# A change to a kernel

A Trainium2 kernel in Tile. Each change is traced through the code before it is run; then its result is given, and at the end why.

## The inputs

From the reference program:

~~~python
kernel_name = 'mk_prb_d2_jaxref_r8_9703f1'
~~~

The reference program's inputs, by name, type and shape:

~~~text
L0_attn_x: float32 [4, 256, 512]
L0_attn_Wq_d: float32 [512, 12]
L0_attn_bq_d: float32 [12]
L0_attn_W_qk: float32 [12, 128]
L0_attn_b_qk: float32 [128]
L0_attn_Wkv_d: float32 [512, 4]
L0_attn_bkv_d: float32 [4]
L0_attn_Wv_u: float32 [4, 512]
L0_attn_bv_u: float32 [512]
L0_attn_Wo: float32 [512, 512]
L0_attn_bo: float32 [512]
L0_ffn_W_gate: float16 [1792, 512]
L0_ffn_W_up: float16 [1792, 512]
L0_ffn_W_down: float16 [512, 1792]
L1_attn_in_proj_w: float32 [512, 2048]
L1_attn_conv_w: float32 [1024, 4]
L1_attn_conv_b: float32 [1024]
L1_attn_x_proj_w: float32 [64, 1024]
L1_attn_dt_proj_w: float32 [1024, 32]
L1_attn_dt_bias: float32 [1024]
L1_attn_A_log: float32 [1024, 16]
L1_attn_D_param: float32 [1024]
L1_attn_out_proj_w: float32 [512, 1024]
L1_attn_dt_ln_w: float32 [32]
L1_attn_B_ln_w: float32 [16]
L1_attn_C_ln_w: float32 [16]
L1_ffn_base_W: float32 [512, 512]
L1_ffn_router_W: float32 [8, 512]
L1_ffn_lora_A: float32 [8, 512, 16]
L1_ffn_lora_B: float32 [8, 16, 512]
~~~

## The kernel

This version passes the check below. Parts that the changes do not touch are left out, as marked.

~~~python
from contextlib import ExitStack
import concourse.bass as bass
import concourse.tile as tile
from concourse import mybir
from concourse._compat import with_exitstack
F16 = mybir.dt.float16
F32 = mybir.dt.float32
F32R = mybir.dt.float32r
AF = mybir.ActivationFunctionType
ALU = mybir.AluOpType
AX = mybir.AxisListType
PSUM = bass.MemoryType.PSUM
DRAM = bass.MemoryType.DRAM
P = 128
B, S, D = 4, 256, 512
T = B * S
NTB = T // P
HC = D // P
NH, KVL, QL = 32, 4, 12
M = 1792
MC = M // P
DIN, NST, KC, RK = 1024, 16, 4, 32
DC = DIN // P
NE, LR = 8, 16
NG = 4
NB = P // NG
LN_EPS = 1e-5
RMS_EPS = 1e-6
C_ID, C_REP, C_MK, C_MQ, C_REV, C_BLK, C_END = 0, 128, 256, 260, 264, 280, 344
V_CW, V_CB, V_DB, V_AL, V_D, V_END = 0, 4, 5, 6, 22, 23
# ... lines 31 to 55 left out
):
    nc = tc.nc
    mm = nc.tensor.matmul
    ctx.enter_context(tc.manual_schedule())
    keep = ctx.enter_context(tc.tile_pool(name="keep", bufs=1))
    x = keep.tile([P, NTB, D], F32, name="x")
    cst = keep.tile([P, C_END], F32, name="cst")
    def load_block(tb, eng):
        eng.dma_start(x[:, tb, :], x_d[tb * P : (tb + 1) * P, :])
# ... lines 65 to 71 left out
    eps = keep.tile([P, 3], F32, name="eps")
# ... lines 73 to 76 left out
    psmm = ctx.enter_context(tc.tile_pool(name="psmm", bufs=3, space=PSUM))
    ps0 = ExitStack()
    pssc = ps0.enter_context(tc.tile_pool(name="pssc", bufs=2, space=PSUM))
    psav = ps0.enter_context(tc.tile_pool(name="psav", bufs=1, space=PSUM))
    pre = ctx.enter_context(tc.tile_pool(name="pre", bufs=1, side="right"))
    att = ExitStack()
    ap1 = att.enter_context(tc.tile_pool(name="att", bufs=1, side="right"))
    wlat = ap1.tile([P, HC, 40], F32, name="wlat")
    nc.sync.dma_start(wlat[:, :, 0:32], wlat_d[:, :, 0:32])
    nc.sync.dma_start(wlat[:, :, 32:40], wlat_d[:, :, QL : QL + 8])
    wqk = ap1.tile([QL, 1 + 2 * P], F32, name="wqk")
    nc.sync.dma_start(wqk, wqk_d)
    blat = ap1.tile([P, 3], F32, name="blat")
    nc.sync.dma_start(blat, blat_d)
    mat = l0.enter_context(tc.tile_pool(name="mat", bufs=1))
    m_att = mat.tile([P, 2, D], F32, name="m_att")
    live = {}
    fold = ExitStack()
    make = fold.enter_context(tc.tile_pool(name="fold", bufs=1))
    bo = mat.tile([1, D + P], F32, name="bo")
    idh = ident.rearrange("p (g h r) -> p g h r", g=4, h=4)
    zq = make.tile([P, 4, 4 + P], F32, name="zq")
    nc.gpsimd.memset(zq, 0.0)
    zs = make.tile([40, P], F32, name="zs")
    nc.gpsimd.memset(zs, 0.0)
    zz = make.tile([40, S], F32, name="zz")
    nc.gpsimd.memset(zz, 0.0)
    selq = ap1.tile([P, 4, 4 + P], F32R, name="selq")
    selk = ap1.tile([40, P], F32R, name="selk")
    ks = ap1.tile([40, S], F32R, name="ks")
    mask = ap1.tile([P, 8], F32, name="mask")
    bhalf = ap1.tile([P, 2], F32, name="bhalf")
    zk = ap1.tile([P, NTB, 56], F32, name="zk")
    nc.gpsimd.memset(zk, 0.0)
    mpl2 = []
    for i in range(2):
        t = ap1.tile([P, 2, 4, 32], F32, name=f"mpl{i}")
# ... lines 114 to 134 left out
    def masks():
        nc.vector.tensor_reduce(
            mask, ident.rearrange("p (h r) -> p r h", h=4)[:, 16:24, :], AX.X, ALU.add
        )
        nc.vector.tensor_scalar_mul(mask, mask, -1.0)
        nc.vector.tensor_scalar_mul(bhalf, blat[:, 0:2], 1.0 / KVL**0.5)
    def fold_load():
        live["wvt"] = ffn.tile([P, 4, P], F32, tag="g", name="wvt", bufs=2)
        nc.sync.dma_start(live["wvt"], wvt_d)
        live["wo"] = ap1.tile([P, 4, D], F32, tag="pe", name="wo", bufs=2)
        nc.sync.dma_start(live["wo"], wo_d)
        nc.sync.dma_start(bo, bo_d)
    def fold_att(hf):
        wvt, wo = live["wvt"], live["wo"]
        pm = psmm.tile([P, D], F32, tag="mm", name="pm")
        for c in range(2):
            mm(pm, lhsT=wvt[:, 2 * hf + c, :], rhs=wo[:, 2 * hf + c, :],
               start=(c == 0), stop=(c == 1 and hf == 1))
        if hf == 0:
            mm(pm, lhsT=bo[:, D : D + P], rhs=bo[:, 0:D], start=False, stop=True)
        nc.scalar.copy(m_att[:, hf, :], pm)
    tok = {}
    def ln_begin(th):
        tok[th] = (
            ap1.tile([P, HC, 512], F32, tag="pe", name="xnT", bufs=2),
            tuple(ffn.tile([P, HC, 512], F32R, tag=f"x{n}", name=f"x{n}") for n in ("hi", "lo")),
            ap1.tile([P, 4, 2], F32, tag="ln_mv", name="mv"),
            ap1.tile([P, 4], F32, tag="ln_rs", name="rs"),
        )
    def ln_stats(th, i):
        mv = tok[th][2]
        st = ap1.tile([P, 6], F32, tag="ln_st", name="st", bufs=2)
        nc.vector.bn_stats(st, x[:, 4 * th + i, :])
        nc.vector.bn_aggr(mv[:, i, :], st)
    def ln_root(th, i, n):
        mv, rs = tok[th][2:]
        nc.scalar.activation(rs[:, i : i + n], mv[:, i : i + n, 1], AF.Sqrt, bias=eps[:, 0:1])
    def ln_scale(th, i, n):
        mv, rs = tok[th][2:]
        if th == 0 or i == 0:
            m = n if th == 0 else 4
            nc.vector.reciprocal(rs[:, i : i + m], rs[:, i : i + m])
        for k in range(i, i + n):
            xn = ap1.tile([P, D], F32, tag="ln_xn", name="xn", bufs=2)
            nc.vector.tensor_scalar(
                xn, x[:, 4 * th + k, :], mv[:, k, 0:1], rs[:, k : k + 1], ALU.subtract, ALU.mult
            )
            tok[th, k] = xn
    def ln_scale_act(th, i, n):
        mv, rs = tok[th][2:]
        sh = ap1.tile([P, 4], F32, tag="ln_sh", name="sh")
        nc.vector.scalar_tensor_tensor(
            sh[:, 0:n], mv[:, i : i + n, 0], -1.0, rs[:, i : i + n], ALU.mult, ALU.mult
        )
        for k in range(i, i + n):
            xn = ap1.tile([P, D], F32, tag="ln_xn", name="xn", bufs=2)
            nc.scalar.activation(xn, x[:, 4 * th + k, :], AF.Identity, bias=sh[:, k - i : k - i + 1],
                                 scale=rs[:, k : k + 1])
            tok[th, k] = xn
    def ln_turn(th, i):
        xnT, (hi, lo) = tok[th][:2]
        pt = psmm.tile([P, HC, P], F32, tag="mm", name="pt")
        for hc in range(HC):
            nc.tensor.transpose(pt[:, hc, :], tok[th, i][:, hc * P : (hc + 1) * P], ident)
        w = slice(i * P, (i + 1) * P)
        nc.scalar.copy(hi[:, :, w], pt)
        nc.scalar.copy(xnT[:, :, w], pt)
        tok[th, i] = pt
    def ln_rest(th, i):
        hi, lo = tok[th][1]
        w = slice(i * P, (i + 1) * P)
        nc.vector.tensor_tensor(lo[:, :, w], tok[th, i], hi[:, :, w].bitcast(F32), ALU.subtract)
    xns, first_ln = {}, {}
    def pre_stats(i):
        if i == 0:
            first_ln["mv"] = ap1.tile([P, 4, 2], F32, tag="ln_mv", name="mv")
            first_ln["rs"] = ap1.tile([P, 4], F32, tag="ln_rs", name="rs")
        st = ap1.tile([P, 6], F32, tag="ln_st", name="st", bufs=2)
        nc.vector.bn_stats(st, x[:, i, :])
        nc.vector.bn_aggr(first_ln["mv"][:, i, :], st)
    def pre_scale():
        mv, rs = first_ln["mv"], first_ln["rs"]
        nc.scalar.activation(rs[:, 0:2], mv[:, 0:2, 1], AF.Sqrt, bias=eps[:, 0:1])
        nc.vector.reciprocal(rs[:, 0:2], rs[:, 0:2])
        nc.vector.scalar_tensor_tensor(
            rs[:, 2:4], mv[:, 0:2, 0], -1.0, rs[:, 0:2], ALU.mult, ALU.mult
        )
        for i in range(2):
            first_ln[i] = ap1.tile([P, D], F32, tag="ln_xn", name="xn", bufs=2)
            nc.scalar.activation(first_ln[i], x[:, i, :], AF.Identity, bias=rs[:, 2 + i : 3 + i],
                                 scale=rs[:, i : i + 1])
        nc.scalar.preload_act_table_set("exp_and_others")
    def pre_turn(i):
        if i == 0:
            xns[0] = pre.tile([P, HC, S], F32, tag="xn1T", name="xn1T")
        pt = psmm.tile([P, HC, P], F32, tag="mm", name="pt")
        for hc in range(HC):
            nc.tensor.transpose(pt[:, hc, :], first_ln[i][:, hc * P : (hc + 1) * P], ident)
        nc.scalar.copy(xns[0][:, :, i * P : (i + 1) * P], pt)
    qs, kms = {}, {}
    def latents(b):
        xnT = tok[b // 2][0][:, :, b % 2 * S : (b % 2 + 1) * S]
        pl = psmm.tile([P, 2, S], F32, tag="mm", name="pl")
# ... lines 238 to 240 left out
        kT = ap1.tile([8, S], F32, tag="kT", name="kT")
        nc.scalar.activation(kT, pl[32:40, 0, :], AF.Identity, bias=blat[32:40, 2:3])
        nc.scalar.copy(ks[0:8, :], kT)
        cq = ap1.tile([P, 512], F32, tag="rd", name="cq")[:QL, 0:S]
# ... lines 245 to 248 left out
        kms[b] = ap1.tile([P, S], F32R, tag="km", name="km", bufs=2)
        p = psmm.tile([P, S], F32, tag="mm", name="pkm")
        mm(p, lhsT=selk, rhs=ks, start=True, stop=True)
        nc.scalar.copy(kms[b], p)
        yield
        pq = psmm.tile([P, 2, S], F32, tag="mm", name="pq")
        q8 = ap1.tile([P, 2, S], F32, tag="q8", name="q8")
# ... lines 256 to 258 left out
        for hf in range(2):
            nc.scalar.activation(q8[:, hf, :], pq[:, hf, :], AF.Identity,
                                 bias=bhalf[:, hf : hf + 1], scale=1.0 / KVL**0.5)
        part = [ap1.tile([P, 2, S], F32R, tag=f"q{n}", name=f"q{n}") for n in ("hi", "lo")]
        nc.scalar.copy(part[0], q8)
        yield
        nc.vector.tensor_tensor(part[1], q8, part[0].bitcast(F32), ALU.subtract)
        pz = psmm.tile([P, 2, P], F32, tag="mm", name="pz")
        for i in range(2):
            mm(pz[:, i, :], lhsT=kT[:, i * P : (i + 1) * P], rhs=ident[0:8, :], start=True, stop=True)
        nc.vector.tensor_copy(zk[:, 2 * b : 2 * b + 2, 24:32], pz[:, :, 0:8])
        yield
        qg = ap1.tile([P, 4, 2, S], F32R, tag="qg", name="qg", bufs=2)
        qs[b] = qg
        for gq in range(4):
            p = psmm.tile([P, 2, S], F32, tag="mm", name="pqg")
# ... lines 275 to 278 left out
            nc.scalar.copy(qg[:, gq], p)
            yield
    def rows(h):
        return slice(32 * h, 32 * h + 32)
    def scores_max(b, k, hp):
        gq, qb = k // 2, k % 2
        sc = pssc.tile([P, 2, 512], F32, tag="sc", name="sc")
        for hf in range(2):
            for i in range(2):
                w = rows(2 * hp + i)
                mm(sc[:, i, hf * S : (hf + 1) * S], lhsT=qs[b][w, gq, hf, qb * P : (qb + 1) * P],
                   rhs=kms[b][w], start=True, stop=True)
        nc.vector.tensor_reduce(
            mpl2[b % 2][:, qb, 2 * hp : 2 * hp + 2, 16 + 2 * gq : 18 + 2 * gq],
            sc.rearrange("p i (f k) -> p i f k", f=2), AX.X, ALU.max,
        )
    def put_max(b, gq):
        pm = psmm.tile([P, S], F32, tag="mm", name="pmT")
# ... lines 297 to 301 left out
        for hf in range(2):
            g = 2 * gq + hf
            q = qs[b][:, gq, hf, :]
            nc.vector.scalar_tensor_tensor(
                q, pm, mask[:, g : g + 1], q.bitcast(F32), ALU.mult, ALU.add
            )
    avs, pes = {}, {}
    def attend(b, k, t):
        c, h4 = k // 4, k % 4
        if t == 0:
            pes[b, k] = ap1.tile([P, 4, 512], F32, tag="pe", name="pe", bufs=2)
        sc = pssc.tile([P, 2, 512], F32, tag="sc", name="scT")
        for j in range(2):
            gq = 2 * t + j
            w = rows(gq ^ h4)
            mm(sc[:, j, :], lhsT=kms[b][w, c * P : (c + 1) * P], rhs=qs[b][w, gq],
               start=True, stop=True)
        nc.scalar.activation(pes[b, k][:, 2 * t : 2 * t + 2, :], sc, AF.Exp)
    def weigh(b, k):
        c, h4 = k // 4, k % 4
        if k == 0:
            avs[b] = psav.tile([P, 2, S], F32, tag="av", name="av")
        for gq in range(4):
            h = gq ^ h4
            mm(avs[b][32 * gq : 32 * gq + 32].rearrange("p a b -> p (a b)"),
               lhsT=zk[:, 2 * b + c, 24 - 8 * h : 56 - 8 * h], rhs=pes[b, k][:, gq, :],
               start=(c == 0 and h4 == 0), stop=(c == 1 and h4 == 3))
    def normalize(b):
        o8 = ffn.tile([P, 2, S], F32, tag="o8", name="o8")
        nc.scalar.copy(o8, avs[b])
        yield
        pd = psmm.tile([P, 2, S], F32, tag="mm", name="pden")
        mm(pd.rearrange("p a b -> p (a b)"), lhsT=rep, rhs=o8.rearrange("p a b -> p (a b)"),
           start=True, stop=True)
        rd = ffn.tile([P, 2, S], F32, tag="rd", name="rd")
        yield
        for i in range(4):
            w = slice(i * S // 4, (i + 1) * S // 4)
            nc.vector.reciprocal(rd[:, :, w], pd[:, :, w])
            nc.vector.tensor_tensor(
                o8ns[b // 2][:, :, b % 2 * S + i * S // 4 : b % 2 * S + (i + 1) * S // 4],
                o8[:, :, w], rd[:, :, w], ALU.mult,
            )
            yield
    o8ns, hids, wgus = {}, {}, {}
    NW = 2 * MC
    def load_w(i):
        if i < 2 * NW:
            t = ffn.tile([P, HC, P], F32R, tag="wgu", name="wgu", bufs=4)
            nc.gpsimd.dma_start(t, wgu_d[i % NW // 2, :, i % 2])
            wgus[i] = t
    def gate_up(th):
        hi, lo = hids[th]
        xs = tok[th][1]
        for m in range(MC):
            for k in range(2):
                i = th * NW + 2 * m + k
                load_w(i + 3)
                if th == 0 and k == 0 and m % 2 == 1:
                    nc.gpsimd.dma_start(wd[:, m - 1 : m + 1, :], wd_d[:, m - 1 : m + 1, :])
                ps = psmm.tile([P, 512], F32, tag="mm", name="pg" if k == 0 else "pu")
                for hc in range(HC):
# ... lines 364 to 366 left out
                    if hc < HC - 1:
                        yield
                if k == 0:
                    g = ffn.tile([P, 512], F32, tag="g", name="g", bufs=2)
                    nc.scalar.activation(g, ps, AF.Tanh, scale=0.5)
                    nc.vector.scalar_tensor_tensor(g, g, 1.0, ps, ALU.add, ALU.mult)
                else:
                    nc.vector.scalar_tensor_tensor(g, g, 0.5, ps, ALU.mult, ALU.mult)
                    nc.scalar.copy(hi[:, m, :], g)
                    nc.gpsimd.tensor_tensor(lo[:, m, :], g, hi[:, m, :].bitcast(F32), ALU.subtract)
                yield
    def down(th, i):
        tb = 4 * th + i
        po = psmm.tile([P, D], F32, tag="mm", name="po")
        for hf in range(2):
            mm(po, lhsT=o8ns[th][:, hf, i * P : (i + 1) * P], rhs=m_att[:, hf, :],
               start=(hf == 0), stop=False)
        yield
        for m in range(MC):
            for j in range(2):
                mm(po, lhsT=hids[th][j][:, m, i * P : (i + 1) * P], rhs=wd[:, m, :],
                   start=False, stop=(m == MC - 1 and j == 1))
            if m < MC - 1 or th:
                yield
        if tb < 5:
            nc.vector.tensor_tensor(x[:, tb, :], x[:, tb, :], po, ALU.add)
        else:
            live["last", tb] = po
        yield
    def add_last(tb):
        nc.vector.tensor_tensor(x[:, tb, :], x[:, tb, :], live.pop(("last", tb)), ALU.add)
    def go(gen, n=1000):
        for _ in range(n):
            if next(gen, 1) == 1:
                break
    def hidden(th):
        o8ns[th] = hid.tile([P, 2, 512], F32, tag="o8n", name="o8n")
        hids[th] = tuple(
            hid.tile([P, MC, 512], F32R, tag=f"h{n}", name=f"h{n}") for n in ("hi", "lo")
        )
    def attention(b, ff, after, step, side=()):
# ... lines 408 to 435 left out
    hid = l0.enter_context(tc.tile_pool(name="hid", bufs=1))
    ffs = ExitStack()
    ffn = ffs.enter_context(tc.tile_pool(name="ffn", bufs=1))
# ... lines 439 to 460 left out
    wd = hid.tile([P, MC, D], F32R, name="wd")
# ... lines 462 to 464 left out
    def maxima(b, pieces, second, side=()):
        side = dict(side)
        for k in range(8):
            for hp in range(2):
                scores_max(b, k, hp)
            for f, *args in side.get(k, ()):
                f(*args)
            go(ff, pieces[k])
            if k in (3, 5, 7):
                put_max(b, k // 2 - 1)
            go(second, 1)
        go(second)
# ... lines 477 to 482 left out
    attention(1, ff, False, 3, {
        0: [(next, norm), (ln_begin, 1)], 1: [(next, norm), (ln_stats, 1, 0)], 2: [(next, norm)],
        3: [(next, norm), (ln_stats, 1, 1)], 4: [(next, norm), (ln_stats, 1, 2)],
        5: [(next, norm), (ln_stats, 1, 3)], 7: [(ln_root, 1, 0, 4), (ln_scale, 1, 0, 2)],
    })
    go(ff, 1)
    weigh(1, 7)
    norm = normalize(1)
    next(norm)
    go(ff)
    ff = (0 for i in range(4) for _ in down(0, i))
    go(ff, 4)
    for n in (1, 2, 2):
        for _ in range(n):
            next(norm)
        go(ff, 3)
    for i in range(4):
# ... lines 500 to 517 left out
    norm = normalize(2)
    attention(3, ff, False, 5, {k: [(next, norm)] for k in range(6)})
    go(ff, 1)
    weigh(3, 7)
    att.close()
    we = ctx.enter_context(tc.tile_pool(name="we", bufs=1, side="right"))
    def weights(d, c0, eng=nc.sync):
        t = we.tile([P, 2, HC, P], F32, tag="w_in", name="w_in", bufs=3)
        eng.dma_start(t, d[:, c0 : c0 + 2])
        return t
    w_of = {("x", 0, 0): weights(inx_d, 0)}
    vec = we.tile([P, DC, V_END], F32, name="vec")
    nc.sync.dma_start(vec, vec_d)
    xpw = we.tile([P, DC, 64], F32, name="xpw")
    lnw = we.tile([64, 1], F32, name="lnw")
    dtw = we.tile([RK, DIN], F32, name="dtw")
    norm = normalize(3)
    next(norm)
    go(ff, 4)
    for _ in norm:
# ... lines 538 to 543 left out
    w1 = ctx.enter_context(tc.tile_pool(name="w1", bufs=1, side="right"))
    psx = ctx.enter_context(tc.tile_pool(name="psx", bufs=1, space=PSUM))
    psy = ctx.enter_context(tc.tile_pool(name="psy", bufs=1, space=PSUM))
    psb = ctx.enter_context(tc.tile_pool(name="psb", bufs=1, space=PSUM))
    scr = ctx.enter_context(tc.tile_pool(name="scr", bufs=4, space=DRAM))
    HALF = DC // 2
    NP = DC // 2
    NU = NST // NG
    PER = DC * NU
    xcs, nrms, dts, szs, crows = {}, {}, {}, {}, {}
    al = w1.tile([P, NG, DC, NST], F32, tag="u", name="al")
    def load_rest():
        for n in range(NG):
            for k in range(NG):
                nc.sync.dma_start(
                    al[n * NB : (n + 1) * NB, k],
                    vec_d[k * NB : (k + 1) * NB, :, V_AL : V_AL + NST],
                )
        nc.sync.dma_start(xpw, xp_d)
        nc.sync.dma_start(lnw, lnw_d)
        nc.sync.dma_start(dtw, dtw_d)
    aneg = w1.tile([P, DC, NG, NU], F32, name="aneg")
    stack = w1.tile([P, NB], F32, name="stack")
    bcsel = w1.tile([64, 2, NU, P], F32, name="bcsel")
    nc.vector.tensor_copy(
        bcsel.rearrange("p k g (n j) -> p (k g n) j", n=NG),
        ident[0:64, RK : RK + 2 * NST].unsqueeze(2).to_broadcast([64, 2 * NST, NB]),
    )
    nc.vector.tensor_reduce(stack, ident.rearrange("p (n j) -> p j n", n=NG), AX.X, ALU.add)
    dgs = w1.tile([P, DC, P], F32, name="dgs")
    pads = []
    for i in range(2):
        t = w1.tile([P, 2, KC - 1 + S], F32, name=f"pad{i}")
        nc.gpsimd.memset(t[:, :, 0 : KC - 1], 0.0)
        pads.append(t)
    decay = []
    made = {}
    early = mybir.DependencyInfo(mybir.DependencyClass.Sync, mybir.DependencyReason.DATA)
    def decay_tile(pool):
        t = pool.tile([P, NG, S], F32, name=f"decay{len(decay)}")
        nc.gpsimd.memset(t[:, :, 0:1], 0.0)
        decay.append(t)
    decay_tile(w1)
    ysum = psy.tile([P, S], F32, name="ysum")
    brow = [psb.tile([P, 2, S], F32, name=f"brow{i}") for i in range(2)]
    def odd(b):
        return act if b % 2 else w1
    def exp_set():
        nc.scalar.preload_act_table_set("natural_log_exp_and_others")
    def inv_root(out, v, e):
        nc.scalar.activation(out, v, AF.Ln, bias=e)
        nc.scalar.activation(out, out, AF.Exp, scale=-0.5)
    def norm_stats(b):
        mv = w1.tile([P, 2, 2], F32, tag="mv1", name="mv1", bufs=2)
        for i in range(2):
            st = w1.tile([P, 6], F32, tag="st1", name="st1", bufs=2)
            nc.vector.bn_stats(st, x[:, 2 * b + i, :])
            nc.vector.bn_aggr(mv[:, i, :], st)
        rs = w1.tile([P, 2], F32, tag="rsn", name="rsn", bufs=2)
        inv_root(rs, mv[:, :, 1], eps[:, 0:1])
        live["ln", b] = mv, rs
    def norm_scale(b):
        mv, rs = live["ln", b]
        sh = w1.tile([P, 2], F32, tag="sh1", name="sh1", bufs=2)
        nc.vector.scalar_tensor_tensor(sh, mv[:, :, 0], -1.0, rs, ALU.mult, ALU.mult)
        out = []
        for i in range(2):
            t = w1.tile([P, D], F32, tag="xnt", name="xnt", bufs=2)
            nc.scalar.activation(t, x[:, 2 * b + i, :], AF.Identity, bias=sh[:, i : i + 1],
                                 scale=rs[:, i : i + 1])
            out.append(t)
        live["xnt", b] = out
    def norm_turn(b, i):
        pt = psmm.tile([P, HC, P], F32, tag="mm", name="pt")
        for hc in range(HC):
            nc.tensor.transpose(pt[:, hc, :], live["xnt", b][i][:, hc * P : (hc + 1) * P], ident)
        live["pt", b, i] = pt
    act, late_w = None, {}
    def norm_copy(b, i):
        if i == 0:
            xns[b] = (act if b % 2 else pre).tile([P, HC, S], F32, tag="xn1T", name="xn1T")
        nc.scalar.copy(xns[b][:, :, i * P : (i + 1) * P], live["pt", b, i])
    def px_mm(b, p, i):
        if i == 0:
            live["px", b, p] = psmm.tile([P, 2, S], F32, tag="mm", name="px")
        w, px = w_of["x", b, p], live["px", b, p]
        for hc in range(HC):
            mm(px[:, i, :], lhsT=w[:, i, hc, :], rhs=xns[b][:, hc, :],
               start=(hc == 0), stop=(hc == HC - 1))
    both = ((1, 0), (1, 3), (2, 1), (2, 3), (3, 1), (3, 3))
    def conv_in(b, p):
        px = live["px", b, p]
        if p == 0:
            xcs[b] = (act if b % 3 else w1).tile([P, DC, S], F32, tag=f"xc{b % 3}", name="xc")
        nc.scalar.copy(pads[p % 2][:, :, KC - 1 :], px)
        v = [vec[:, 2 * p + i, :] for i in range(2)]
        if b:
            dg = live["dg"] = w1.tile([P, KC, P], F32, tag="dg", name="dg")
            for k in range(KC):
                nc.scalar.activation(dg[:, k, :], ident, AF.Identity, scale=v[0][:, V_CW + k : V_CW + k + 1])
        tp = live["tap"] = w1.tile([P, KC - 1, S], F32, tag="tap", name="tap")
        if (b, p) in both:
            tp = tp.rearrange("p k t -> p (k t)")
            for k in range(KC):
                nc.scalar.activation(tp[:, k * P : (k + 1) * P], ident, AF.Identity,
                                     scale=v[1][:, V_CW + k : V_CW + k + 1])
        else:
            nc.scalar.activation(xcs[b][:, 2 * p + 1, :], px[:, 1, :], AF.Identity,
                                 bias=v[1][:, V_CB : V_CB + 1], scale=v[1][:, V_CW + KC - 1 : V_CW + KC])
            for k in range(KC - 1):
                nc.scalar.activation(tp[:, k, :], pads[p % 2][:, 1, k : k + S], AF.Identity,
                                     scale=v[1][:, V_CW + k : V_CW + k + 1])
        if b == 0:
            nc.scalar.activation(px[:, 0, :], px[:, 0, :], AF.Identity, bias=v[0][:, V_CB : V_CB + 1],
                                 scale=v[0][:, V_CW + KC - 1 : V_CW + KC])
    def conv_taps(b, p):
        px, c = live["px", b, p], 2 * p
        if b == 0:
            for k in range(KC - 1):
                nc.vector.scalar_tensor_tensor(
                    px[:, 0, :] if k < KC - 2 else xcs[b][:, c, :], pads[p % 2][:, 0, k : k + S],
                    vec[:, c, V_CW + k : V_CW + k + 1], px[:, 0, :], ALU.mult, ALU.add,
                )
        else:
# ... lines 668 to 674 left out
        if (b, p) not in both:
            xc = xcs[b][:, c + 1, :]
            for k in range(KC - 1):
                nc.gpsimd.tensor_tensor(xc, xc, live["tap"][:, k, :], ALU.add)
    def conv_out(b, p):
        for i in range(1 + ((b, p) in both)):
            c = 2 * p + i
            nc.scalar.activation(xcs[b][:, c, :], live["px", b, p][:, i, :], AF.Identity,
                                 bias=vec[:, c, V_CB : V_CB + 1])
    def conv_silu(b, z=None):
        nc.scalar.activation(xcs[b], xcs[b], AF.Silu)
        if z is not None:
            gate_silu(*z)
        else:
            exp_set()
    def pp_mm(b, h):
        if h == 0:
            live["pp"] = psmm.tile([P, 2, S], F32, tag="mm", name="pp")
        for c in range(h * HALF, (h + 1) * HALF):
            mm(live["pp"][:64, 0, :], lhsT=xpw[:, c, :], rhs=xcs[b][:, c, :],
               start=(c == 0), stop=(c == DC - 1))
    def pp_square(b):
        pp = live["pp"]
        sq = w1.tile([64, S], F32, tag="sq", name="sq")
        nc.scalar.activation(sq, pp[:64, 0, :], AF.Square)
        mm(pp[:64, 1, :], lhsT=cst[:64, C_BLK : C_BLK + 64], rhs=sq, start=True, stop=True)
        live["rs"] = w1.tile([64, S], F32, tag="sq", name="rs1")
        inv_root(live["rs"], pp[:64, 1, :], eps[:64, 1:2])
    def pp_norm(b):
        rs = live["rs"]
        nrms[b] = w1.tile([64, S], F32, tag="nrm", name="nrm")
        nc.vector.scalar_tensor_tensor(
            nrms[b], live["pp"][:64, 0, :], lnw[:, 0:1], rs, ALU.mult, ALU.mult
        )
    def b_rows(b, i):
        for g in (2 * i, 2 * i + 1):
            mm(brow[i][:, g % 2, :], lhsT=bcsel[:, 0, g, :], rhs=nrms[b], start=True, stop=True)
    def c_rows(b, i):
        pc = psmm.tile([P, 2, S], F32, tag="mm", name="pcr")
        for j in range(2):
            mm(pc[:, j, :], lhsT=bcsel[:, 1, 2 * i + j, :], rhs=nrms[b], start=True, stop=True)
        if i == 0:
            crows[b] = odd(b).tile([P, NU, S], F32, tag="cr", name="cr")
        nc.scalar.copy(crows[b][:, 2 * i : 2 * i + 2, :], pc)
    def step_in(b, h, q, part=(0, 1)):
        if q == 0 and part[0] == 0:
            dts[b, h] = odd(h).tile([P, HALF, S], F32, tag="dt", name="dt")
            live["u"] = w1.tile([P, HALF, S], F32, tag="u", name="u")
        pd = psmm.tile([P, 2, S], F32, tag="mm", name="pdt")
# ... lines 724 to 727 left out
        for i in part:
            j = 2 * q + i
            db = vec[:, h * HALF + j, V_DB : V_DB + 1]
            nc.scalar.activation(live["u"][:, j, :], pd[:, i, :], AF.Abs, bias=db)
            nc.scalar.activation(dts[b, h][:, j, :], pd[:, i, :], AF.Relu, bias=db)
    def step_exp(b, h, q=slice(0, 4)):
        if q.start == 0:
            live["lw"] = w1.tile([P, HALF, S], F32, tag="lw", name="lw")
            live["e"] = w1.tile([P, HALF, S], F32, tag="e", name="e")
        u, w, e = (live[n][:, q, :] for n in ("u", "lw", "e"))
        nc.scalar.activation(u, u, AF.Exp, scale=-1.0)
        nc.scalar.activation(w, u, AF.Identity, bias=1.0)
        nc.scalar.activation(e, w, AF.Identity, bias=eps[:, 2:3])
        nc.scalar.activation(w, w, AF.Ln)
    def one_step(c):
        pd = psmm.tile([P, 2, S], F32, tag="mm", name="pdt")[:, 0, :]
        mm(pd, lhsT=dtw[:, c * P : (c + 1) * P], rhs=nrms[0][0:RK, :], start=True, stop=True)
        t = live["one"] = w1.tile([P, KC - 1, S], F32, tag="tap", name="one")
        u, w, e = (t[:, k, :] for k in range(3))
        db = vec[:, c, V_DB : V_DB + 1]
        nc.scalar.activation(u, pd, AF.Abs, bias=db)
        nc.scalar.activation(dts[0, 0][:, c, :], pd, AF.Relu, bias=db)
        nc.scalar.activation(u, u, AF.Exp, scale=-1.0)
        nc.scalar.activation(w, u, AF.Identity, bias=1.0)
        nc.scalar.activation(e, w, AF.Identity, bias=eps[:, 2:3])
        nc.scalar.activation(w, w, AF.Ln)
    def one_out(c):
        u, w, e = (live["one"][:, k, :] for k in range(3))
        dt = dts[0, 0][:, c, :]
        nc.gpsimd.tensor_tensor(e, u, e, ALU.subtract)
        nc.gpsimd.tensor_tensor(e, e, w, ALU.add)
        nc.gpsimd.tensor_tensor(dt, dt, e, ALU.add)
    def step_out(b, h, q, k):
        s = slice(2 * q, 2 * q + 2)
        e, dt = live["e"][:, s, :], dts[b, h][:, s, :]
        if k == 0:
            nc.gpsimd.tensor_tensor(e, live["u"][:, s, :], e, ALU.subtract)
        elif k == 1:
            nc.gpsimd.tensor_tensor(e, e, live["lw"][:, s, :], ALU.add)
        else:
            nc.gpsimd.tensor_tensor(dt, dt, e, ALU.add)
            send("dt", b, 2 * h + q, dt)
    def step_x(b, p):
        du = w1.tile([P, 2, S], F32, tag="xnt", name="du", bufs=2)
        q = 2 * (p % (NP // 2))
        nc.gpsimd.tensor_tensor(
            du, dts[b, p // (NP // 2)][:, q : q + 2, :], xcs[b][:, 2 * p : 2 * p + 2, :], ALU.mult
        )
        send("du", b, p, du)
    def send(n, b, p, t):
        live[n, b, p] = scr.tile([2, P, S], F32, tag=n, name=f"{n}d")
        nc.sync.dma_start(live[n, b, p].rearrange("c p t -> p c t"), t)
    def spread(n, b, c):
        t = w1.tile([P, NG, S], F32, tag=f"{n}s", name=f"{n}s", bufs=2)
        src = live[n, b, c // 2][c % 2].rearrange("(k j) t -> j k t", k=NG)
        made[n, b, c] = [nc.sync.dma_start(t[i * NB : (i + 1) * NB], src) for i in range(NG)]
        live[n + "s", b, c] = t
    def pz_mm(b, p, i):
        if i == 0:
            live["pz", b, p] = psmm.tile([P, 2, S], F32, tag="mm", name="pz1")
        w, pz = w_of["z", b, p], live["pz", b, p]
        for hc in range(HC):
            mm(pz[:, i, :], lhsT=w[:, i, hc, :], rhs=xns[b][:, hc, :],
               start=(hc == 0), stop=(hc == HC - 1))
    def gate_silu(b, *ps):
        for p in ps:
            szs[b, p] = act.tile([P, 2, S], F32, tag="sz", name="sz", bufs=3)
            nc.scalar.activation(szs[b, p], live["pz", b, p], AF.Silu)
        exp_set()
    lent = {"d": ("d", "w_in", "d", "w_in"), "h": ("w_in", "lw", "e", "u")}
    ahead = 3
    def lend(n, u):
        tag = lent[n][u]
        pool, bufs = (we, 3) if tag == "w_in" else (w1, 1)
        return pool.tile([P, NG, S], F32, tag=tag, name=n, bufs=bufs)
    def decays(u):
# ... lines 804 to 808 left out
        else:
            da = lend("d", u)
            nc.gpsimd.memset(da[:, :, 0:1], 0.0)
        live["da", u] = da
        for k in range(NG):
            made["da", u] = nc.scalar.activation(
                da[:, k, 1:], live["dts", b, c][:, k, 1:], AF.Exp, scale=aneg[:, c, k, g : g + 1]
            )
    def scan_in(u):
        b, c, g = u // PER, u % PER // NU, u % NU
        if u >= 8:
            i = nc.vector.engine_nop()
            first = made["du", b, c] if g == 0 else []
            for j in (*first, made["da", u], made["hc", u - 4], made["sum", u - 4]):
                tc.add_manual_dep(i.ins, j.ins.name, early, reason="the scan's waits")
        bx = psx.tile([P, NG, S], F32, tag="bx", name="bx")
        nc.vector.tensor_tensor(
            bx, brow[g // 2][:, g % 2, :].unsqueeze(1).to_broadcast([P, NG, S]), live["dus", b, c], ALU.mult
        )
        live["bx"] = bx
    def scan(u, parts=1):
        b, c, g = u // PER, u % PER // NU, u % NU
        da, bx = live.pop(("da", u)), live["bx"]
        if u < len(lent["h"]):
            h = lend("h", u)
        else:
            h = act.tile([P, NG, S], F32, tag="h", name="h", bufs=4)
        for k in range(parts):
            n = slice(k * NG // parts, (k + 1) * NG // parts)
            nc.vector.tensor_tensor_scan(
                h[:, n].rearrange("p n t -> p (n t)"), da[:, n].rearrange("p n t -> p (n t)"),
                bx[:, n].rearrange("p n t -> p (n t)"), 0.0, ALU.mult, ALU.add,
            )
            made["hc", u] = (nc.vector if k == NG - 1 else nc.gpsimd).tensor_tensor(
                h[:, n], h[:, n],
                crows[b][:, g, :].unsqueeze(1).to_broadcast([P, NG // parts, S]), ALU.mult,
            )
        live["hc", u] = h
    def states_sum(u):
        b, c, g = u // PER, u % PER // NU, u % NU
        hc = live.pop(("hc", u))
        if g == 0:
            mm(ysum, lhsT=dgs[:, c, :], rhs=xcs[b][:, c, :], start=True, stop=False)
        for k in range(NG):
            made["sum", u] = mm(ysum[k * NB : (k + 1) * NB, :], lhsT=stack, rhs=hc[:, k, :],
                                start=False, stop=(g == NU - 1))
    def take_sum(b, c):
        (nc.scalar.copy if b or c else nc.vector.tensor_copy)(xcs[b][:, c, :], ysum)
    def gate(b, c):
        nc.gpsimd.tensor_tensor(
            xcs[b][:, c, :], xcs[b][:, c, :], szs[b, c // 2][:, c % 2, :], ALU.mult
        )
    def router(b, i):
        if i == 0:
            live["ml"] = act.tile([P, NR, NE + P], F32, tag="ml", name="ml")
        pr = psmm.tile([P, NE + P], F32, tag="mm", name="pr")
        for hc in range(HC):
            mm(pr, lhsT=xns[b + i // 2][:, hc, i % 2 * P : (i % 2 + 1) * P], rhs=late_w["rl"][:, hc, :],
               start=(hc == 0), stop=(hc == HC - 1))
        nc.scalar.copy(live["ml"][:, i, :], pr)
    NR = 4
    m1 = w1.tile([P, NR], F32, name="m1")
    b2 = w1.tile([P, NR], F32, name="b2")
    ex = w1.tile([P, NR, NE], F32, name="ex")
    sel2 = w1.tile([P, NR, NE], F32, name="sel2")
    rev = cst[:, C_REV : C_REV + NE].unsqueeze(1).to_broadcast([P, NR, NE])
    def over(v):
        return v.unsqueeze(2).to_broadcast([P, NR, NE])
    def first_of(out, tmp, val, top):
        nc.vector.tensor_reduce(top, val, AX.X, ALU.max)
        nc.vector.tensor_tensor(tmp, val, over(top), ALU.is_equal)
        nc.vector.tensor_tensor(tmp, tmp, rev, ALU.mult)
        nc.vector.tensor_reduce(m1, tmp, AX.X, ALU.max)
        nc.vector.tensor_tensor(out, tmp, over(m1), ALU.is_equal)
    def route_exp(b):
        lg = live["ml"][:, :, 0:NE]
        nc.vector.tensor_reduce(m1, lg, AX.X, ALU.max)
        nc.vector.tensor_tensor(ex, lg, over(m1), ALU.subtract)
        nc.scalar.activation(ex, ex, AF.Exp)
    def route(b):
        w = psx.tile([P, NG, S], F32, tag="bx", name="w")
        m2 = w[:, 0, 0:NR]
        sel, best, tmp = (
            w[:, k, 0 : NR * NE].rearrange("p (i e) -> p i e", e=NE) for k in (1, 2, 3)
        )
        first_of(sel, sel, ex, m2)
        nc.vector.scalar_tensor_tensor(best, sel, -4.0, ex, ALU.mult, ALU.add)
        first_of(sel2, tmp, best, b2)
        nc.vector.tensor_tensor(sel, sel, sel2, ALU.add)
        nc.vector.tensor_tensor(sel, sel, ex, ALU.mult)
        nc.vector.tensor_tensor(m2, m2, b2, ALU.add)
        nc.vector.reciprocal(b2, m2)
        nc.vector.scalar_tensor_tensor(sel, sel, 2.0, over(b2), ALU.mult, ALU.mult)
        for n in range(2):
            mid = act.tile([P, 2, NE, LR], F32, tag="mid", name="mid", bufs=2)
            for i in (2 * n, 2 * n + 1):
                nc.vector.tensor_tensor(
                    mid[:, i % 2], live["ml"][:, i, NE:].rearrange("p (e r) -> p e r", r=LR),
                    sel[:, i, :].unsqueeze(2).to_broadcast([P, NE, LR]), ALU.mult,
                )
            live["mid", b + n] = mid
    def expert_turn(b):
        pt = psmm.tile([P, S], F32, tag="mm", name="pt1")
        for i in range(2):
            nc.tensor.transpose(
                pt[:, i * P : (i + 1) * P], live["mid", b][:, i].rearrange("p e r -> p (e r)"), ident
            )
        live["mt"] = act.tile([P, S], F32, tag="mt", name="mt")
        nc.scalar.copy(live["mt"], pt)
    def dense(b, i, k):
        if k == 0:
            live["po", b, i] = psmm.tile([P, D], F32, tag="mm", name="po1")
        for hc in (2 * k, 2 * k + 1):
            mm(live["po", b, i], lhsT=xns[b][:, hc, i * P : (i + 1) * P], rhs=late_w["bw"][:, hc, :],
               start=(hc == 0), stop=False)
    def expert_out(b, i):
        mm(live["po", b, i], lhsT=ident, rhs=x[:, 2 * b + i, :], start=False, stop=False)
        mm(live["po", b, i], lhsT=live["mt"][:, i * P : (i + 1) * P], rhs=late_w["lb"],
           start=False, stop=False)
    def out_mm(b, i, c):
        mm(live["po", b, i], lhsT=xcs[b][:, c, i * P : (i + 1) * P], rhs=late_w["ow"][:, c, :],
           start=False, stop=(c == DC - 1))
    def out_x(b, i, side=0):
        tb = 2 * b + i
        (nc.vector.tensor_copy if side else nc.scalar.copy)(x[:, tb, :], live.pop(("po", b, i)))
        (nc.scalar if side else nc.sync).dma_start(out_d[tb * P : (tb + 1) * P, :], x[:, tb, :])
    def load_x(b, p):
        w_of["x", b, p] = weights(inx_d, 2 * p)
    def load_z(b, p):
        w_of["z", b, p] = weights(inz_d, 2 * p)
# ... lines 939 to 941 left out
    for c in range(DC):
        nc.gpsimd.tensor_scalar(
            dgs[:, c, :], ident, vec[:, c, V_D : V_D + 1], 1.0, ALU.mult, ALU.mult
        )
    for p in range(NP):
# ... lines 947 to 957 left out
    for i in range(2):
        v = vec[:, 6 + i, :]
        nc.scalar.activation(px[:, i, :], px[:, i, :], AF.Identity, bias=v[:, V_CB : V_CB + 1],
                             scale=v[:, V_CW + KC - 1 : V_CW + KC])
    for i in range(2):
        for k in range(KC - 1):
            nc.vector.scalar_tensor_tensor(
                px[:, i, :] if k < KC - 2 else xcs[0][:, 6 + i, :], pads[1][:, i, k : k + S],
                vec[:, 6 + i, V_CW + k : V_CW + k + 1], px[:, i, :], ALU.mult, ALU.add,
            )
    nc.scalar.activation(xcs[0][:, 0:6, :], xcs[0][:, 0:6, :], AF.Silu)
    nc.scalar.activation(xcs[0][:, 6:8, :], xcs[0][:, 6:8, :], AF.Silu)
    exp_set()
    sel = w1.tile([P, KC - 1, S], F32, tag="tap", name="sel").rearrange("p k t -> p (k t)")
    nc.vector.tensor_copy(
        sel[:, 0 : NG * P].rearrange("p (k n j) -> p k n j", k=NG, n=NG),
        ident.rearrange("p (k j) -> p k j", k=NG).unsqueeze(2).to_broadcast([P, NG, NG, NB]),
    )
    for n in range(NG):
        w = slice(n * NB, (n + 1) * NB)
        nc.scalar.activation(
            aneg[w], al[w].rearrange("p k c (g n) -> p c k g n", n=NG)[:, :, :, :, n], AF.Exp
        )
    nc.gpsimd.tensor_scalar(aneg, aneg, -1.0, 1.0, ALU.mult, ALU.mult)
    go(ff, 8)
    pp_mm(0, 0)
# ... lines 984 to 987 left out
    for j in range(2):
        step_in(0, 0, 0, (j,))
        step_exp(0, 0, slice(j, j + 1))
    b_rows(0, 0)
    c_rows(0, 0)
    u, e, lw = live["u"], live["e"], live["lw"]
    dt = dts[0, 0]
    du = w1.tile([P, 2, S], F32, tag="xnt", name="du", bufs=2)
    for j, eng in ((0, nc.vector), (1, nc.gpsimd)):
        eng.tensor_tensor(e[:, j, :], u[:, j, :], e[:, j, :], ALU.subtract)
        eng.tensor_tensor(e[:, j, :], e[:, j, :], lw[:, j, :], ALU.add)
        eng.tensor_tensor(dt[:, j, :], dt[:, j, :], e[:, j, :], ALU.add)
        eng.tensor_tensor(du[:, j, :], dt[:, j, :], xcs[0][:, j, :], ALU.mult)
    go(ff, 5)
    pdts = psx.tile([P, NG, S], F32, tag="bx", name="pdts")
    for k in range(NG):
        mm(pdts[:, k, :], lhsT=sel[:, k * P : (k + 1) * P], rhs=dt[:, 0, :], start=True, stop=True)
    live["dts", 0, 0] = w1.tile([P, NG, S], F32, tag="dts", name="dts", bufs=2)
    live["dus", 0, 0] = w1.tile([P, NG, S], F32, tag="dus", name="dus", bufs=2)
    nc.vector.tensor_copy(live["dts", 0, 0], pdts)
    for i in range(2):
        pdu = psmm.tile([P, 2, S], F32, tag="mm", name="pdus")
        for k in range(2):
            mm(pdu[:, k, :], lhsT=sel[:, (2 * i + k) * P : (2 * i + k + 1) * P], rhs=du[:, 0, :],
               start=True, stop=True)
        nc.vector.tensor_copy(live["dus", 0, 0][:, 2 * i : 2 * i + 2, :], pdu)
    for n, t in (("dt", dt[:, 1, :]), ("du", du[:, 1, :])):
        live[n, 0, 0] = scr.tile([2, P, S], F32, tag=n, name=f"{n}d")
# ... lines 1016 to 1024 left out
    def open_act():
        nonlocal act
        l0.close()
        act = ctx.enter_context(tc.tile_pool(name="act", bufs=1))
        for _ in range(ahead):
            decay_tile(act)
        for n, shape, d in (("rl", [P, HC, NE + P], rl_d), ("bw", [P, HC, D], base_d),
                            ("lb", [P, D], lb_d), ("ow", [P, DC, D], ow_d)):
            late_w[n] = act.tile(shape, F32, name=n), d
    def load_late(n, k=0, of=1):
        t, d = late_w[n]
        w = slice(k * t.shape[1] // of, (k + 1) * t.shape[1] // of)
        nc.sync.dma_start(t[:, w], d[:, w])
        if k == of - 1:
            late_w[n] = t
    at, mid_at, late_at, end_at = {}, {}, {}, {}
    def put(b, s, f, *a):
        at.setdefault(b * PER + s, []).append((f, a))
    def put_mid(b, s, f, *a):
        mid_at.setdefault(b * PER + s, []).append((f, a))
    def put_end(b, s, f, *a):
        end_at.setdefault(b * PER + s, []).append((f, a))
    def put_late(b, s, f, *a):
        late_at.setdefault(b * PER + s, []).append((f, a))
    for b in range(B):
        nxt = b + 1
        if b:
# ... lines 1052 to 1055 left out
            put(b, 3, out_x, b - 1, 1)
            put(b, 4, dense, b - 1, 0, 0)
            put(b, 5, dense, b - 1, 0, 1)
            put(b, 5, expert_out, b - 1, 0)
            for c in range(DC):
                put(b, 6 + c if c < 2 or nxt == B else 14 + c, out_mm, b - 1, 0, c)
            put(b, 15 if nxt == B else 23, out_x, b - 1, 0)
        else:
            put(b, 1, one_out, 2)
            put(b, 1, one_step, 3)
            put(b, 2, one_out, 3)
            put_late(b, 2, load_z, b, 0)
            put_late(b, 2, lambda: send("dt", 0, 1, dts[0, 0][:, 2:4, :]))
            put_late(b, 2, step_x, b, 1)
            put(b, 4, load_z, b, 1)
            put(b, 9, load_late, "rl")
# ... lines 1072 to 1080 left out
            put(b, 12, gate_silu, b, 1)
            put_late(b, 1, add_last, 5)
            put_late(b, 3, add_last, 6)
            put_late(b, 4, add_last, 7)
        if b:
            put(b, 0, gate_silu, b, 0, 1)
        put(b, 1 if b else 5, step_in, b, 1, 0)
        put(b, 2 if b else 6, step_in, b, 1, 1)
        put(b, 3 if b else 7, step_exp, b, 1)
        for q, us in enumerate(((5, 6, 7), (10, 12, 14)) if b else ((9, 10, 11), (13, 15, 16))):
            for k in range(3):
                put(b, us[k], step_out, b, 1, q, k)
# ... lines 1093 to 1105 left out
        if nxt < B:
# ... lines 1107 to 1109 left out
            put(b, 3 if b else 5, norm_turn, nxt, 0)
            (put if b else put_late)(b, 4 if b else 5, norm_copy, nxt, 0)
            put(b, 4 if b else 5, norm_turn, nxt, 1)
            (put if b else put_late)(b, 5, norm_copy, nxt, 1)
            for p in range(NP):
                put(b, 2 * p if b else (5, 6, 9, 9)[p], load_x, nxt, p)
                for i in range(2):
                    put(b, 6 + o + 2 * p + i, px_mm, nxt, p, i)
                put(b, 8 + o + 2 * p, conv_in, nxt, p)
                put(b, 9 + o + 2 * p, conv_taps, nxt, p)
            put(b, 16 + o, conv_out, nxt, NP - 1)
            put(b, 16 + o, conv_silu, nxt, (b, 2))
            put_end(b, 17, pp_mm, nxt, 0)
            put(b, 18, pp_mm, nxt, 1)
            put(b, 19, pp_square, nxt)
            put_mid(b, 21, pp_norm, nxt)
            put_late(b, 21, step_in, nxt, 0, 0)
            put(b, 22, step_in, nxt, 0, 1)
            put(b, 22, c_rows, nxt, 0)
            if b % 2 == 0:
                put(b, 23, route_exp, b)
            put(b, 23, step_exp, nxt, 0, slice(0, 2))
            put(b, 23, step_exp, nxt, 0, slice(2, 4))
            put(b, 23, c_rows, nxt, 1)
            for q in range(2):
                for k in range(3):
                    put(b, 24 + 3 * q + k, step_out, nxt, 0, q, k)
            put(b, 27, step_x, nxt, 0)
            put(b, 27, spread, "dt", nxt, 0)
            put(b, 29, spread, "du", nxt, 0)
            put(b, 30, step_x, nxt, 1)
            put(b, 30, b_rows, nxt, 0)
            put(b, 31, spread, "dt", nxt, 1)
            put(b, 23, load_z, nxt, 0)
            put(b, 25, load_z, nxt, 1)
            for k, u in enumerate((27, 28, 29, 31)):
                put(b, u, pz_mm, nxt, k // 2, k % 2)
            if b % 2 == 0:
                for i, u in enumerate((16, 17, 19, 20)):
                    put(b, u, router, b, i)
                put(b, 25, route, b)
            put(b, 26, expert_turn, b)
            put(b, 25, dense, b, 1, 0)
            put(b, 26, dense, b, 1, 1)
            put(b, 28, expert_out, b, 1)
        else:
            put(b, 12, expert_turn, b)
            put(b, 17, dense, b, 0, 0)
            put(b, 18, dense, b, 0, 1)
            put(b, 18, expert_out, b, 0)
            put(b, 20, dense, b, 1, 0)
            put(b, 21, dense, b, 1, 1)
            put(b, 21, expert_out, b, 1)
    total = B * PER
    late, gated = [], []
    due = {}
    for v in range(5, total):
        due.setdefault(max(v - ahead + (v % PER == 0), 3), []).append(v)
    for u in range(total + 2):
        last = u - 2
        shut = (last // PER, last % PER // NU) if last >= 0 and last % NU == NU - 1 else None
        if shut and shut != (0, 0) and u < total:
            take_sum(*shut)
# ... lines 1173 to 1183 left out
        if u > total:
            b, c = shut
            for i in range(2):
                w = slice(i * P, (i + 1) * P)
                nc.vector.tensor_tensor(xcs[b][:, c, w], ysum[:, w], szs[b, c // 2][:, c % 2, w], ALU.mult)
        if u < total:
            scan(u, 1 if u < total - 1 else 4)
# ... lines 1191 to 1218 left out
def _layout(i):
    import numpy as np
    def f32(shape):
        return np.zeros(shape, np.float32)
    def chunked(w, n=P):
        return w.reshape(-1, n, w.shape[1]).transpose(1, 0, 2)
# ... lines 1225 to 1232 left out
    cst[:, C_REV : C_REV + 2 * NE] = np.tile(np.arange(NE, 0, -1), 2)[None, :]
# ... lines 1234 to 1263 left out
    )
    lora_a = i["L1_ffn_lora_A"].transpose(1, 0, 2).reshape(D, NE * LR)
    return {
        "x": i["L0_attn_x"].reshape(T, D),
# ... lines 1268 to 1286 left out
        "rl": chunked(np.concatenate([i["L1_ffn_router_W"].T, lora_a], axis=1)),
        "lb": i["L1_ffn_lora_B"].reshape(NE * LR, D),
    }
def kernel(**inputs):
# ... lines 1291 to 1296 left out
    for name, a in laid.items():
        a = np.ascontiguousarray(a)
        arrays[f"in_{name}"] = a
        args.append(
            nc.dram_tensor(f"in_{name}", a.shape, mybir.dt.from_np(a.dtype), kind="ExternalInput").ap()
        )
    args.append(nc.dram_tensor("out_0", (T, D), F32, kind="ExternalOutput").ap())
# ... lines 1304 to 1308 left out
~~~

## The check

Each version is built for the chip and then run in the instruction-level simulator with its race detector on. The run must end, and the outputs must be finite and agree with the reference within bounds. A version can fail by a data race, a semaphore race, a deadlock, NaN or inf, wrong values, a read of memory that it has not written, or a refusal by the build. The simulator fills memory that was never written with NaN and refuses most reads of bytes that still belong to an earlier tile. Tile gives a tile its slot at its first write; tiles of one tag take their slots in the order in which the code first writes them, while other ready work may be reordered; a deadlock over slots is found when the kernel is built. The race detector takes semaphore waits and drains, with what follows from them, as order. Queue order serves between TensorE's matmuls and transposes, except in the row-tile case below; on another engine it does not order a compute instruction's write after an earlier compute instruction's read, whatever the distance. It also counts as data races, when nothing orders them, two engines on one PSUM bank and 32-partition quadrant, reads included; two matmuls from different row tiles of one tiling mode into one bank and quadrant; and two Pool instructions in which different Q7 cores both read or both write the same 16 partitions, the cores being counted from each operand's start partition. A wait on an engine's compute instruction covers its earlier compute instructions. Most reads of SBUF or PSUM bytes last written under another tensor's name are refused, padding included.

## Change 1, to the kernel above

~~~diff
--- before.py
+++ after.py
@@ -867,46 +867,54 @@
                start=(hc == 0), stop=(hc == HC - 1))
         nc.scalar.copy(live["ml"][:, i, :], pr)
     NR = 4
-    m1 = w1.tile([P, NR], F32, name="m1")
-    b2 = w1.tile([P, NR], F32, name="b2")
-    ex = w1.tile([P, NR, NE], F32, name="ex")
-    sel2 = w1.tile([P, NR, NE], F32, name="sel2")
+    m1, b2, e2 = (w1.tile([P, NR], F32, name=n) for n in ("m1", "b2", "e2"))
+    dl, sel1, sel2 = (w1.tile([P, NR, NE], F32, name=n) for n in ("dl", "sel1", "sel2"))
     rev = cst[:, C_REV : C_REV + NE].unsqueeze(1).to_broadcast([P, NR, NE])
     def over(v):
         return v.unsqueeze(2).to_broadcast([P, NR, NE])
-    def first_of(out, tmp, val, top):
-        nc.vector.tensor_reduce(top, val, AX.X, ALU.max)
-        nc.vector.tensor_tensor(tmp, val, over(top), ALU.is_equal)
-        nc.vector.tensor_tensor(tmp, tmp, rev, ALU.mult)
-        nc.vector.tensor_reduce(m1, tmp, AX.X, ALU.max)
-        nc.vector.tensor_tensor(out, tmp, over(m1), ALU.is_equal)
-    def route_exp(b):
+    def route():
+        vec_ = nc.vector
         lg = live["ml"][:, :, 0:NE]
-        nc.vector.tensor_reduce(m1, lg, AX.X, ALU.max)
-        nc.vector.tensor_tensor(ex, lg, over(m1), ALU.subtract)
-        nc.scalar.activation(ex, ex, AF.Exp)
-    def route(b):
-        w = psx.tile([P, NG, S], F32, tag="bx", name="w")
-        m2 = w[:, 0, 0:NR]
-        sel, best, tmp = (
-            w[:, k, 0 : NR * NE].rearrange("p (i e) -> p i e", e=NE) for k in (1, 2, 3)
+        vec_.tensor_reduce(m1, lg, AX.X, ALU.max)
+        yield
+        vec_.tensor_tensor(dl, lg, over(m1), ALU.subtract)
+        yield
+        vec_.scalar_tensor_tensor(sel1, dl, 0.0, rev, ALU.is_equal, ALU.mult)
+        yield
+        vec_.tensor_reduce(m1, sel1, AX.X, ALU.max)
+        yield
+        vec_.tensor_tensor(sel1, sel1, over(m1), ALU.is_equal)
+        yield
+        vec_.scalar_tensor_tensor(dl, sel1, -3e38, dl, ALU.mult, ALU.add)
+        yield
+        vec_.tensor_reduce(b2, dl, AX.X, ALU.max)
+        nc.scalar.activation(e2, b2, AF.Exp)
+        nc.scalar.activation(m1, e2, AF.Identity, bias=1.0)
+        yield
+        vec_.tensor_tensor(sel2, dl, over(b2), ALU.is_equal)
+        yield
+        vec_.tensor_tensor(sel2, sel2, rev, ALU.mult)
+        yield
+        vec_.tensor_reduce(b2, sel2, AX.X, ALU.max)
+        yield
+        vec_.tensor_tensor(sel2, sel2, over(b2), ALU.is_equal)
+        yield
+        vec_.reciprocal(m1, m1)
+        yield
+        vec_.tensor_tensor(sel2, sel2, over(e2), ALU.mult)
+        yield
+        vec_.tensor_tensor(sel1, sel1, sel2, ALU.add)
+        yield
+        vec_.scalar_tensor_tensor(sel1, sel1, 2.0, over(m1), ALU.mult, ALU.mult)
+        yield
+    def expert_mid(b, n):
+        mid = act.tile([P, 2, NE, LR], F32, tag="mid", name="mid", bufs=2)
+        i = slice(2 * n, 2 * n + 2)
+        nc.gpsimd.tensor_tensor(
+            mid, live["ml"][:, i, NE:].rearrange("p i (e r) -> p i e r", r=LR),
+            sel1[:, i, :].unsqueeze(3).to_broadcast([P, 2, NE, LR]), ALU.mult,
         )
-        first_of(sel, sel, ex, m2)
-        nc.vector.scalar_tensor_tensor(best, sel, -4.0, ex, ALU.mult, ALU.add)
-        first_of(sel2, tmp, best, b2)
-        nc.vector.tensor_tensor(sel, sel, sel2, ALU.add)
-        nc.vector.tensor_tensor(sel, sel, ex, ALU.mult)
-        nc.vector.tensor_tensor(m2, m2, b2, ALU.add)
-        nc.vector.reciprocal(b2, m2)
-        nc.vector.scalar_tensor_tensor(sel, sel, 2.0, over(b2), ALU.mult, ALU.mult)
-        for n in range(2):
-            mid = act.tile([P, 2, NE, LR], F32, tag="mid", name="mid", bufs=2)
-            for i in (2 * n, 2 * n + 1):
-                nc.vector.tensor_tensor(
-                    mid[:, i % 2], live["ml"][:, i, NE:].rearrange("p (e r) -> p e r", r=LR),
-                    sel[:, i, :].unsqueeze(2).to_broadcast([P, NE, LR]), ALU.mult,
-                )
-            live["mid", b + n] = mid
+        live["mid", b + n] = mid
     def expert_turn(b):
         pt = psmm.tile([P, S], F32, tag="mm", name="pt1")
         for i in range(2):
@@ -1126,8 +1134,6 @@
             put_late(b, 21, step_in, nxt, 0, 0)
             put(b, 22, step_in, nxt, 0, 1)
             put(b, 22, c_rows, nxt, 0)
-            if b % 2 == 0:
-                put(b, 23, route_exp, b)
             put(b, 23, step_exp, nxt, 0, slice(0, 2))
             put(b, 23, step_exp, nxt, 0, slice(2, 4))
             put(b, 23, c_rows, nxt, 1)
@@ -1142,16 +1148,21 @@
             put(b, 31, spread, "dt", nxt, 1)
             put(b, 23, load_z, nxt, 0)
             put(b, 25, load_z, nxt, 1)
-            for k, u in enumerate((27, 28, 29, 31)):
+            for k, u in enumerate((27, 28, 29, 31) if b % 2 else (27, 28, 31, 31)):
                 put(b, u, pz_mm, nxt, k // 2, k % 2)
             if b % 2 == 0:
-                for i, u in enumerate((16, 17, 19, 20)):
+                for i, u in enumerate((16, 17, 18, 19)):
                     put(b, u, router, b, i)
-                put(b, 25, route, b)
-            put(b, 26, expert_turn, b)
-            put(b, 25, dense, b, 1, 0)
-            put(b, 26, dense, b, 1, 1)
-            put(b, 28, expert_out, b, 1)
+                choice = route()
+                for k in range(15):
+                    (put_late, put_mid)[k % 2](b, 20 + (k + 1) // 2, next, choice)
+                put_late(b, 27, expert_mid, b, 0)
+                put_late(b, 28, expert_mid, b, 1)
+            o = 3 if b % 2 == 0 else 0
+            put(b, 26 + o, expert_turn, b)
+            put(b, 25 + o, dense, b, 1, 0)
+            put(b, 26 + o, dense, b, 1, 1)
+            put(b, 28 + o, expert_out, b, 1)
         else:
             put(b, 12, expert_turn, b)
             put(b, 17, dense, b, 0, 0)
~~~

### Trace

1. The diff, hunk by hunk.
   - Hunk 1a: w1 tiles `m1, b2, e2` ([P,4]) and `dl, sel1, sel2` ([P,4,8]) replace `m1, b2, ex, sel2`.
   - Hunk 1b: generator `route()` replaces `first_of`, `route_exp` and `route`. The psx `bx` tile `w` goes away.
   - Hunk 1c: `expert_mid(b, n)` writes `mid` (act, bufs=2) with one Pool `tensor_tensor` of shape [P,2,8,16].
   - Hunk 2: the `route_exp` entry at 23 is removed.
   - Hunk 3: for even b, `pz_mm` moves to 27, 28, 31, 31 and the routers to 16..19. `route()` is spread over 20..27, and `expert_mid` runs late at 27 and 28. `expert_turn`, `dense` and `expert_out` move by `o` = 3. psmm tag "mm" (bufs=3) is affected.

2. Does every route step run? The yields follow: reduce m1, dl, sel1, reduce m1, sel1, dl, reduce b2 with two activations, sel2, sel2, reduce b2, sel2, reciprocal, sel2, sel1, sel1. That is 15, and `range(15)` gives 15 `next` calls. Call 15 runs the last `scalar_tensor_tensor` and stops at yield 15, so there is no StopIteration.

3. Do they run before `expert_mid`? k=0 is late 20, k=1 mid 21, k=2 late 21, k=6 late 23, k=13 mid 27, k=14 late 27. `put_late(b, 27, expert_mid, b, 0)` is appended after k=14 in the same list. The question is whether mid precedes late in one unit, since the dispatch lines are left out. `put_mid(b, 21, pp_norm, nxt)` writes `nrms[nxt]`, and `put_late(b, 21, step_in, nxt, 0, 0)` is the projection that consumes it; `step_in`'s matmul is left out, but `one_step` shows the same projection reading `nrms`. Mid therefore comes first, and sel1 is final before Pool reads it.

4. Is `live["ml"]` ready? `lg` is evaluated at the first `next`, in late 20. Routers 0..3 run at units 16, 17, 18, 19; i=0 makes the tile and each `nc.scalar.copy` fills row i. All four rows are written. `xns[b+1]` was copied by unit 5, and "rl" was requested at 9.

5. Arithmetic. Step 2 gives dl = lg − max, exactly 0 at the maximum. Step 3 gives (dl == 0)·rev, with rev running 8..1. Steps 4 and 5 keep the first maximum as 1. Step 6 gives sel1·(−3e38) + dl: at the winner about −3e38, inside fp32's 3.4e38; elsewhere −0 + dl = dl. Step 7 gives b2 = second maximum ≤ 0, e2 = exp(b2), m1 = 1 + e2. Steps 8 to 11 pick the first entry equal to b2. Zeros do not match, because the new b2 is at least 1. Then m1 = 1/(1+e2) and sel1 = 2(sel1 + sel2·e2)·m1. The old form was 2·ex·sel/(1 + ex2), with ex = 1 at the top. The values agree, ties included: with b2 = 0, e2 = 1.

6. Reuse of small tiles. Does step 10 overwrite `b2` before ACT's Exp has read it? It is a write after a read across engines on one tracked tile, so Tile inserts the wait. `m1` is read by DVE at step 5, written by ACT at step 7 and read by DVE at step 12, and both crossings are tracked. `dl` and `sel1` in place are elementwise over identical patterns. Between batches, unit 84 (b=2) writes `m1` and unit 85's step 3 overwrites sel1, long after the Pool read at 28, and also tracked.

7. Do the generator-made tiles alias in a bufs=1 pool? They carry distinct names and no tag. `brow` is built the same way in `psb` with bufs=1, and both halves are used together (`brow[g // 2]`), so distinct names give distinct storage.

8. Legality. `expert_mid` on Pool has all operands in SBUF: ml in act, sel1 in w1, mid in act. The ml view is steps 136, 16, 1 over 2, 8, 16; sel1 is 8, 1, 0. The output is 2·128 contiguous floats. The question is whether three free dimensions fit. The Trainium skill's page "DVE: scalar operands, raw-bit mode, write accounting and state across instructions" gives tensor_tensor's layout as three 3-D patterns, and the page "SBUF — State Buffer" puts the partitions in a separate channel count, so three step pairs suffice. That is a DVE page, though; Pool's use of the layout is taken as the same instruction. `is_equal` as op0 with immediate 0.0 has its comparison and multiply in legal positions. `bias=1.0` on Identity appears in `step_exp`. Exp and Identity need no new table policy.

9. `mid` lifetime. mid 0 is written at 27 and read by `expert_turn(0)` at 29. mid 1 is written at 28 and read at b=1 unit 26, i.e. 58. mid 2 is written at 91 and takes a slot free since 29. mid 3, at 92, takes the slot read at 58. mid 3 is read at b=3 unit 12. All ordered.

10. psmm slots, even b. Before: po at 25, pt1 at 26 (released by its copy), pz0 at 27, pz1 at 29. After: pz0 at 27, po at 28, pt1 at 29 released by `nc.scalar.copy(live["mt"], pt)`, pz1 at 31. Does pz1 have to reuse pz0's slot? Slots come from the free pool; before the change pz1 would likewise have been fourth after po, which lives until `out_x` at next unit 3. So it takes pt1's slot. Held at the end of 31: pz0, pz1, po, exactly three. Next unit 0, `gate_silu(b, 0, 1)` frees two before `step_in` at 1. No cycle appears.

11. Routers at 18 and 19, b=2: po(1,0) is held from 4 to 23, pp from end 17 to mid 21, and pr is the third. At 19 that already fitted. At 18 a hidden `pz_mm(b, 3)` could compete; its placement is left out, so nothing printed shows a fourth holder.

12. The po chain and `mt`: `dense` k=0 (start) at 28, k=1 at 29, `expert_out` at 31 after mt at 29, then the hidden out_mm in the next batch. `mt` is single-buffered; the next write is at b+1 unit 26, after `expert_out(b, 0)` at its unit 5. For b=2, the next is b=3 unit 12, also after 5. Order kept.

13. w_in slots: z0's last read stays 28 and z1's stays 31, so loads find the same free slots as before.

14. `o` is reassigned after all its printed uses in the loop body. Its original assignment is left out; no printed line before the loop sets it, and with `6 + o` used inside `if nxt < B`, an assignment inside the body is indicated but not printed. Were it outside, b=1 would see 3 and `conv_silu` would land at 19, after `pp_mm` at 17. No printed line shows that.

15. The removed psx tile: `w` held `bx`'s single slot between scans. Its removal takes away only waits concerning that tile. `scan_in` names its own deps (`made["hc", u-4]`, `made["sum", u-4]`), none from route. PSUM operands vanish from routing, so no new bank sharing arises. Space grows by one small and one 128-byte tile per partition; the total cannot be formed.

16. Weighing. No fault is established. The riskiest new access is Pool's read of `sel1` at late 27, closed by list order after k=14 and Tile's wait on the DVE write. The slot pressure around 28..31 closes at three. What remains open is hidden: `o` and a possible holder at 18. The forecast is a pass.

Verdict before the run: it passes the check (chance of passing: 83 in 100).

### Result

The version passed the check. It also gave the right result on a Trainium2 chip.

## Why change 1 passed

A near version deadlocked:

~~~text
DeadlockException: Deadlock detected!
Tile pt1_3762 (needed by I-3763, InstMatmult from kernel.py::921) is waiting for a slot of tag 'mm' of pool 'psmm' (bufs=3); all of that tag's slots are held by po1_3732, pz1_3676, pz1_3727.
Tile dts_3885 (needed by I-3886, InstDMACopy from kernel.py::783) is waiting for a slot of tag 'dts' (without tag= or offset=, a tile's tag is its name) of pool 'w1' (bufs=2); all of that tag's slots are held by dts_3671, dts_3784.
If the tiles on a line above must be live at the same time, raise bufs= for their tag or give some of them another tag.
  line 1315, in kernel: with tile.TileContext(nc) as tc:
~~~

From that version to this one:

~~~diff
--- before.py
+++ after.py
@@ -1149,19 +1149,19 @@
             put(b, 23, load_z, nxt, 0)
             put(b, 25, load_z, nxt, 1)
-            for k, u in enumerate((27, 28, 29, 31)):
+            for k, u in enumerate((27, 28, 29, 31) if b % 2 else (27, 28, 31, 31)):
                 put(b, u, pz_mm, nxt, k // 2, k % 2)
             if b % 2 == 0:
-                for i, u in enumerate((16, 17, 19, 20)):
+                for i, u in enumerate((16, 17, 18, 19)):
                     put(b, u, router, b, i)
                 choice = route()
                 for k in range(15):
-                    (put_late, put_mid)[k % 2](b, 21 + (k + 1) // 2, next, choice)
-                put_late(b, 28, expert_mid, b, 0)
-                put_late(b, 29, expert_mid, b, 1)
-            o = 4 if b % 2 == 0 else 0
+                    (put_late, put_mid)[k % 2](b, 20 + (k + 1) // 2, next, choice)
+                put_late(b, 27, expert_mid, b, 0)
+                put_late(b, 28, expert_mid, b, 1)
+            o = 3 if b % 2 == 0 else 0
             put(b, 26 + o, expert_turn, b)
             put(b, 25 + o, dense, b, 1, 0)
             put(b, 26 + o, dense, b, 1, 1)
-            put(b, 28 + o - o // 4, expert_out, b, 1)
+            put(b, 28 + o, expert_out, b, 1)
         else:
             put(b, 12, expert_turn, b)
~~~

The tightest place is tag "mm" of `psmm` (bufs=3) at the end of an even batch. In the passing version `pz_mm` for pair 0 runs at 27 and 28, `dense(b, 1, 0)` takes `po` at 28, and `expert_turn` takes `pt1` at 29: three tiles. `nc.scalar.copy(live["mt"], pt)` frees `pt1`, and only at 31 does the second `pz1` take a slot. `put(b, 0, gate_silu, b, 0, 1)` frees both `pz1` tiles in the next batch. The line that keeps it right is `(27, 28, 31, 31)` with `o = 3`.

The near version had pairs at 27, 28, 29, 31 and `o = 4`. The second `pz1` opened at 29, `po1` at 29 and `pt1` was wanted at 30. The message names exactly these holders: `po1_3732, pz1_3676, pz1_3727`, with `pt1_3762` waiting. `po` cannot end before its `expert_out`, which reads the `mt` that `pt1` feeds, and the Silu reads that free the `pz1` tiles come in later code. The waiting `dts_3885` is likely a consequence, since the message does not say why its holders stay.

The rule comes from the check and the message: a tag's tiles live at once must not exceed bufs, and slots go in code order of first writes.

The trace in hindsight. The forecast was right. Step 10 decided it: its order `pz0` 27, `po` 28, `pt1` 29, `pz1` 31 recounts to three held tiles at 29 and again at 31, with two freed at next unit 0. The fifteen yields, the `next` places 20 to 27, and `mid` units 27, 28, 91, 92 with reads at 29, 58, 93, 108 also recount. Steps 11 and 14 rested on left-out lines (a possible fourth holder at 18, where `o` is first set), and step 3 inferred the order of mid and late. The pass settles all three for the build and simulator, and the chip gave the right result. Step 8's use of a DVE layout page for Pool is likewise settled in effect for this instruction.

To carry over. When a change moves a transpose or matmul that needs a PSUM slot among long-lived tiles of one tag, list the holders unit by unit in code order, up to the reads that free them. Check that the short-lived tile comes before the last long-lived one takes the final slot.
